# A change to a kernel

A Trainium2 kernel in raw Bass. Each change is traced through the code before it is run; then its result is given, and at the end why.

## The inputs

From the reference program:

~~~python
kernel_name = 'mk_hybrid_d1_jaxref_r8_0edd76'
~~~

The reference program's inputs, by name, type and shape:

~~~text
L0_attn_a_hidden_states: float32 [4, 512, 512]
L0_attn_a_Wqkv: float32 [512, 544]
L0_attn_a_Wo: float32 [512, 512]
L0_attn_b_wq: float32 [512, 4096]
L0_attn_b_wk: float32 [512, 1024]
L0_attn_b_wv: float32 [512, 1024]
L0_attn_b_wo: float32 [4096, 512]
L0_ffn_c1_w: float32 [16, 512]
L0_ffn_c2_w: float32 [1792, 16]
L0_ffn_w1: float32 [1792, 512]
L0_ffn_w2t: float32 [1792, 512]
~~~

## The kernel

This version passes the check below. Parts that the changes do not touch are left out, as marked.

~~~python
from contextlib import ExitStack
import concourse.bass as bass
import numpy as np
from concourse import mybir
F32 = mybir.dt.float32
F32R = mybir.dt.float32r
BF16 = mybir.dt.bfloat16
ALU = mybir.AluOpType
ACT = mybir.ActivationFunctionType
AX = mybir.AxisListType
P = 128
NB, S, D = 4, 512, 512
DT = D // P
# ... lines 14 to 22 left out
def f32(ap):
    return ap.bitcast(F32)
def sb_in(nc, stack):
    return lambda name, shape, dt=F32: stack.enter_context(nc.sbuf_tensor(name, shape, dt))
def ps_in(nc, stack):
    return lambda name, shape, dt=F32: stack.enter_context(nc.psum_tensor(name, shape, dt))
def sem_in(nc, tag=""):
    return lambda name: nc.alloc_semaphore(name=tag + name)
def load_x(nc, x, xt, ident):
    with ExitStack() as st:
        sb, ps, sem = sb_in(nc, st), ps_in(nc, st), sem_in(nc)
        rows = sb("x_rows", [P, NB, ST, D])
        pt = [ps(f"x_turned{i}", [P, DT, P]) for i in range(8)]
        landed = [sem(f"x_landed{b}") for b in range(NB)]
# ... lines 37 to 39 left out
        block = st.enter_context(nc.Block())
        @block.sync
        def _(e):
            for b in range(NB):
                e.dma_start(rows[:, b], xv[b]).then_inc(landed[b], 16)
        @block.tensor
        def _(e):
            for n in range(NB * ST):
                b, t = divmod(n, ST)
                if t == 0:
                    e.wait_ge(landed[b], 16)
                if n >= 8:
                    e.wait_ge(kept[n % 2], n // 2 - 3)
                for d in range(DT):
                    mm = e.transpose(pt[n % 8][:, d], rows[:, b, t, d * P:(d + 1) * P], ident[:, :])
                mm.then_inc(turned, 1)
# ... lines 56 to 59 left out
        def _(e):
            for n in range(0, NB * ST, 2):
                keep(e, n, e.tensor_copy)
        @block.scalar
        def _(e):
            for n in range(1, NB * ST, 2):
                keep(e, n, e.copy)
def store_x(nc, out, xt, ident):
    with ExitStack() as st:
        sb, ps, sem = sb_in(nc, st), ps_in(nc, st), sem_in(nc)
# ... lines 70 to 75 left out
        block = st.enter_context(nc.Block())
        @block.tensor
        def _(e):
            for n in range(NB * ST):
                if n >= 8:
                    e.wait_ge(kept[n % 2], n // 2 - 3)
                for d in range(DT):
                    mm = e.transpose(pt[n % 8][:, d * P:(d + 1) * P], xt[:, d, n * P:(n + 1) * P], ident[:, :])
                mm.then_inc(turned, 1)
# ... lines 85 to 88 left out
        def _(e):
            for n in range(0, NB * ST, 2):
                keep(e, n, e.tensor_copy)
        @block.scalar
        def _(e):
            for n in range(1, NB * ST, 2):
                keep(e, n, e.copy)
        @block.sync
        def _(e):
            for n in range(0, NB * ST, 2):
                e.wait_ge(kept[0], n // 2 + 1)
                e.wait_ge(kept[1], n // 2 + 1)
                e.dma_start(ov[:, n:n + 2], rows[:, n:n + 2]).then_inc(stored, 16)
            e.wait_ge(stored, 16 * NB * ST // 2)
class Chain:
    def __init__(self, e, sem, before=0):
        self.e, self.sem, self.before, self.n = e, sem, before, 0
# ... lines 106 to 109 left out
def ffn(nc, tag, drams, xt, consts):
    c1_w, c2_w, w1, w2t = drams
    ident, identb, ones, rev = consts
    with ExitStack() as st:
        sb, ps, sem = sb_in(nc, st), ps_in(nc, st), sem_in(nc)
# ... lines 115 to 118 left out
        c1h, c1l = (sb(f"{tag}c1_{x}", [P, DT, CROWS], F32R) for x in ("high", "low"))
        c2s = sb(f"{tag}c2_stacked", [CROWS, INTER], F32R)
        zh, zl = (sb(f"{tag}z_{x}", [P, DT, S], F32R) for x in ("high", "low"))
# ... lines 122 to 132 left out
        hh, hl = (sb(f"{tag}hidden_{x}", [P, 2, S], F32R) for x in ("high", "low"))
# ... lines 134 to 155 left out
        cleared, c_in = sem(f"{tag}c_rows_cleared"), sem(f"{tag}c_landed")
        w1_in = [sem(f"{tag}w1_landed{i}") for i in range(len(groups))]
        w2_in = [sem(f"{tag}w2_landed{i}") for i in range(NCH)]
        turned, w_high, w_low = (sem(f"{tag}weights_{x}") for x in ("turned", "high_ready", "low_ready"))
# ... lines 160 to 179 left out
        def use(it, what, i=0):
            n = BEFORE.index(what) if it is None else order.index((what, i)) + len(BEFORE)
            return n % 2, (0 if it is None else it * HALF) + n // 2 + 1
        def aux_write(e, it, what, i=0):
# ... lines 184 to 187 left out
        def aux_read(e, it, what, i=0):
# ... lines 189 to 191 left out
        def aux_done(e, it, what, i=0):
# ... lines 193 to 204 left out
        block = st.enter_context(nc.Block())
        @block.sync
        def _(e):
            e.wait_ge(cleared, 3)
            for r in range(CROWS // 32):
                rows = slice(32 * r, 32 * r + RANK)
                e.dma_start(c1r[rows, :], c1_w).then_inc(c_in, 16)
                for half in range(2):
                    e.dma_start(c2r[half][:, :, rows], c2_w.rearrange("(h t p) r -> h p t r", h=2, p=P)[half])\
                        .then_inc(c_in, 16)
            w1v = w1.rearrange("(t p) (d k) -> t p d k", p=P, k=P)
            for i, (g, n) in enumerate(groups):
                for t in range(g, g + n):
                    e.dma_start(w1_raw[:, :, t * P:(t + 1) * P], w1v[t]).then_inc(w1_in[i], 16)
            w2v = w2t.rearrange("(t p) d -> p t d", p=P)
            for i in range(NCH):
                e.dma_start(w2_raw[:, 2 * i:2 * i + 2], w2v[:, 2 * i:2 * i + 2]).then_inc(w2_in[i], 16)
        @block.tensor
        def _(e):
# ... lines 224 to 248 left out
            def var(it):
# ... lines 250 to 332 left out
            e.wait_ge(w_low, len(jobs))
            loop(e, body)
        @block.vector
        def _(e):
            def centre(it):
                bank, free = aux_read(e, it, "mean")
                e.tensor_tensor(zf[:, :, :], xt[:, :, bass.ts(batch_after(it), S)],
                                bank[:, :].unsqueeze(1).broadcast_to([P, DT, S]), ALU.subtract).then_inc(free, 1)
# ... lines 341 to 350 left out
            def low_z(it):
                for d in range(DT):
                    e.wait_ge(zh_ready, of_ln(it, DT) + d + 1)
                    e.tensor_tensor(zl[:, d], zf[:, d], f32(zh[:, d]), ALU.subtract).then_inc(zl_ready, 1)
            def stack_t(it):
                e.wait_ge(t_high, of_ln(it, 1) + 1)
                bank, free = aux_read(e, it, "T")
                e.tensor_tensor(ts[32:64, :], bank[32:64, :], f32(ts[32:64, :]), ALU.subtract).then_inc(free, 1)
# ... lines 359 to 403 left out
            def low_weights(which):
                for j in which:
                    _, _, src, lo, hi = places(j)
                    e.wait_ge(w_high, j + 1)
                    e.tensor_tensor(lo, src, f32(hi), ALU.subtract).then_inc(w_low, 1)
# ... lines 409 to 422 left out
        def _(e):
# ... lines 424 to 437 left out
            def high_z(it):
# ... lines 439 to 441 left out
                for d in range(DT):
                    e.copy(zh[:, d], zf[:, d]).then_inc(zh_ready, 1)
            def high_w2(i):
                e.wait_ge(w2_in[i], 16)
                e.copy(w2h[:, 2 * i:2 * i + 2], w2_raw[:, 2 * i:2 * i + 2]).then_inc(w2_high, 1)
            def high_t(it):
                bank, _ = aux_read(e, it, "T")
                e.copy(ts[:, :], bank[0:CROWS, :]).then_inc(t_high, 1)
            def body(it, first):
                for c in range(NCH):
# ... lines 452 to 455 left out
                    for j in (2 * c, 2 * c + 1):
                        e.wait_ge(h_masked, it * IT + j + 3)
                        e.wait_ge(h_used, it * IT + j + 1)
                        e.copy(hh[:, j % 2], hm[:, :]).then_inc(hh_ready, 1)
# ... lines 460 to 471 left out
            def high_weights(which):
                for j in which:
                    src, hi, _, _, _ = places(j)
                    e.wait_ge(turned, j + 1)
                    e.copy(hi, src).then_inc(w_high, 1)
# ... lines 477 to 489 left out
        def _(e):
            def sum_x(it, chain):
                if it is not None:
                    e.wait_ge(z_ready, it + 1)
                    if not first_batch(it):
                        e.wait_ge(acc_added, it - 1)
                here = xt[:, :, bass.ts(batch_after(it), S)]
                chain(e.tensor_tensor(tmp[2][:, :], here[:, 0], here[:, 1], ALU.add))
                chain(e.tensor_tensor(tmp[2][:, :], tmp[2][:, :], here[:, 2], ALU.add))
                e.tensor_tensor(tmp[2][:, :], tmp[2][:, :], here[:, 3], ALU.add).then_inc(x_summed, 1)
            def sum_squares(it, n):
                e.wait_ge(sq_ready, of_ln(it, DT) + n + 2)
                if n:
                    e.wait_ge(sq_added, of_ln(it, 3) + n)
                e.tensor_tensor(tmp[2][:, :], tmp[0][:, :] if n == 0 else tmp[2][:, :], tmp[(n + 1) % 2][:, :],
                                ALU.add).then_inc(sq_added, 1)
            def low_hidden(it, j):
                e.wait_ge(hh_ready, it * IT + j + 1)
                e.tensor_tensor(hl[:, j % 2], hm[:, :], f32(hh[:, j % 2]), ALU.subtract).then_inc(hl_ready, 1)
            def body(it, first):
                sum_x(it, Chain(e, pool_step, it * 2 + 2))
                for c in range(NCH):
                    low_hidden(it, 2 * c)
                    low_hidden(it, 2 * c + 1)
                    if first and c + 1 < NCH:
                        low_w2(c + 1)
                    if c == 2:
                        sum_squares(it, 0)
                    if c == 3:
                        sum_squares(it, 1)
                        sum_squares(it, 2)
            def low_w2(i):
                e.wait_ge(w2_high, i + 1)
                e.tensor_tensor(w2l[:, 2 * i:2 * i + 2], w2_raw[:, 2 * i:2 * i + 2], f32(w2h[:, 2 * i:2 * i + 2]), ALU.subtract).then_inc(w2_low, 1)
            e.memset(c1r, 0.0).then_inc(cleared, 1)
            for x in c2r:
                e.memset(x, 0.0).then_inc(cleared, 1)
            sum_x(None, Chain(e, pool_step))
            for n in range(3):
                sum_squares(None, n)
            low_w2(0)
            loop(e, body)
AH, AD = 32, 16
PAIRS = AH // 2
HG = AH // 4
KV = 48
VROWS = 80
R_QHI, R_QLO, R_BIAS, R_MAX, R_QHI2, R_ZERO = 0, 16, 32, 38, 40, 56
# ... lines 538 to 585 stand in the diff
    wqkv, wo = drams
    with ExitStack() as st:
        sb, ps, sem = sb_in(nc, st), ps_in(nc, st), sem_in(nc)
        q_dram = nc.dram_tensor("a_q_stacked", [2, 64, PAIRS, S], F32).ap()
        k_dram = nc.dram_tensor("a_k_stacked", [2, P, S], F32).ap()
        o_dram = nc.dram_tensor("a_out_parts", [NB, 2, AH * AD, S], F32).ap()
        sums_dram, inv_dram = (nc.dram_tensor(f"a_exp_{x}", [NB, AH, S], F32).ap() for x in ("sums", "inverses"))
        wh, wl = (sb(f"a_wq_{x}", [P, DT, AH * AD], F32R) for x in ("high", "low"))
        wkvh, wkvl = (sb(f"a_wkv_{x}", [P, DT, KV], F32R) for x in ("high", "low"))
        woh, wol = (sb(f"a_wo_{x}", [P, DT, D], F32R) for x in ("high", "low"))
        ka = [sb(f"a_keys{i}", [P, S], F32R) for i in range(2)]
        kan = [sb(f"a_keys_next{i}", [P, S], F32R) for i in range(2)]
        vs, vn = sb("a_values", [P, ST, VROWS], F32R), sb("a_values_next", [P, ST, VROWS], F32R)
# ... lines 599 to 606 stand in the diff
        tmp = [sb(f"a_ln_tmp{i}", [P, S]) for i in range(3)]
        pf = sb("a_probs", [P, 4, S])
        ph, pl = (sb(f"a_probs_{x}", [P, 4, S], F32R) for x in ("high", "low"))
        ot = sb("a_out", [VROWS, 2, 2, 4, P])
        qsh, qsl = (sb(f"a_q_part_{x}", [P, 2, S], F32R) for x in ("high", "low"))
        kxh, kxl = (sb(f"a_k_part_{x}", [KV, S], F32R) for x in ("high", "low"))
        vt = sb("a_v_by_dim", [AD, S])
        at = zf[:, 0:3]
        sums = sb("a_sums_tile", [P, AH * S // P])
        ath, atl = (sb(f"a_out_{x}", [P, DT, S], F32R) for x in ("high", "low"))
        mx = sb("a_max", [P, 2, AH])
        mh, ml = (sb(f"a_minus_max_{x}", [AH, 2, P], F32R) for x in ("high", "low"))
        mbank = [ps(f"a_max_scores{i}", [P, S]) for i in range(2)]
        sbank = [ps(f"a_scores{i}", [P, S]) for i in range(2)]
        obank = [ps(f"a_o_sum{i}", [P, S]) for i in range(2)]
        misc = [ps(f"a_misc{i}", [P, S]) for i in range(2)]
        names = ("max_full", "max_read", "scores_full", "exp_done", "low_by_vector", "low_by_pool", "pv_done", "o_copied",
# ... lines 624 to 633 stand in the diff
        prepare = [("KV", 0), ("Vt", 0)] + [("Q", m) for m in range(DT)]
        small = {MEAN: ("mean", 0), VAR: ("var", 0)}
        small |= {KEYS + 2 * n: x for n, x in enumerate(prepare)}
        small |= {OUT + 18 + 3 * d: ("Wo", d) for d in range(DT)}
        small |= {n: ("mT", qt) for n, qt in zip(TURNS, range(2, ST + 2))}
        searches = [(0, 17, 2), (19, 41, 3), (43, 56, 4), (58, 73, 5)]
# ... lines 640 to 645 stand in the diff
                self.small = {k: x for k, x in sorted(small.items())
                              if not (first and x[0] == "Wo") and not (last and x in ahead_only)}
# ... lines 648 to 701 left out
        block = st.enter_context(nc.Block())
        @block.tensor
        def _(e):
# ... lines 705 to 712 left out
            def small_product(b, kind, i):
# ... lines 714 to 729 left out
                elif kind == "mT":
                    step, par = step_of(b, i)
                    e.wait_ge(s["max_read"], (step + 1) * AH)
# ... lines 733 to 739 left out
            def max_scores(b, qt, j):
                step, _ = step_of(b, qt)
# ... lines 742 to 747 left out
                wait(e, s["max_read"], step * AH + j - 1)
# ... lines 749 to 769 left out
            def weigh(b, g):
# ... lines 771 to 774 left out
                for x in (ph, pl):
                    mm = e.matmul(obank[hg % 2][0:VROWS, :], vs[:, kt, :], x[:, g % 4, :], start=kt == 0 and x is ph,
                                  stop=kt == qt and x is pl)
                mm.then_inc(s["pv_done"], 1)
            def body(b):
                for kind, *x in b.steps():
                    if kind != "read":
# ... lines 782 to 787 stand in the diff
            batches(e, body)
            for d in range(DT):
                small_product(Finish(), "Wo", d)
        @block.vector
        def _(e):
            def read_small(b, kind, i, chain):
# ... lines 794 to 797 left out
                elif kind == "var":
                    e.wait_ge(misc_full[k], n)
                    e.tensor_scalar(tmp[0][:, :], bank[:, :], LN_EPS, None, ALU.add).then_inc(free, 1)
                elif kind == "KV":
                    e.wait_ge(s["kv_high"], b.ahead() + 1)
                    e.scalar_tensor_tensor(kxl[32:KV, :], bank[32:KV, :], AD ** -0.5, f32(kxh[32:KV, :]), ALU.mult,
                                           ALU.subtract).then_inc(s["kv_low"], 1)
                    e.wait_ge(s["kv_low"], b.ahead() + 1)
                    e.sem_inc(free, 1)
                elif kind == "Vt":
                    e.wait_ge(s["v_high"], b.ahead() + 1)
                    e.tensor_tensor(vn[:, :, 32:32 + AD], bank[:, 0:ST * AD].rearrange("p (t d) -> p t d", t=ST),
                                    f32(vn[:, :, 0:AD]), ALU.subtract).then_inc(s["v_low"], 1)
                    e.wait_ge(s["v_low"], b.ahead() + 1)
                    e.sem_inc(free, 1)
                elif kind == "Q":
                    e.wait_ge(s["q_high"], b.ahead() * DT + i + 1)
                    e.tensor_tensor(qsl[:, i % 2], bank[:, :], f32(qsh[:, i % 2]), ALU.subtract).then_inc(s["q_low"], 1)
                    e.wait_ge(s["q_low"], b.ahead() * DT + i + 1)
                    e.sem_inc(free, 1)
                elif kind == "mT":
                    step, par = step_of(b, i)
                    e.wait_ge(s["m_high"], step + 1)
                    e.scalar_tensor_tensor(ml[:, par], bank[0:AH, 0:P], -1.0, f32(mh[:, par]), ALU.mult,
                                           ALU.subtract).then_inc(s["m_low"], 1)
# ... lines 823 to 828 left out
            def centre(b, d):
# ... lines 830 to 835 left out
                e.tensor_tensor(zf[:, d], xt[:, d, bass.ts(0 if b.it is None else b.it + 1, S)], misc[k][:, :],
                                ALU.subtract).then_inc(s["centred"], 1)
# ... lines 838 to 847 left out
            def find_max(b, qt, j):
                step, par = step_of(b, qt)
                pair, half = divmod(j, 2)
                e.wait_ge(s["max_full"], step * AH + j + 1)
# ... lines 852 to 855 left out
                                ALU.max).then_inc(s["max_read"], 1)
            def low_probs(b, g):
# ... lines 858 to 871 stand in the diff
                e.wait_ge(s["k_landed"], 96 * (b.it + 1))
                wait(e, s["pv_done"], b.it * UB)
                e.tensor_copy(ka[0][:, :], kan[0][:, :]).then_inc(s["keys_kept"], 1)
                e.tensor_copy(ka[1][:, :], kan[1][:, :]).then_inc(s["keys_kept"], 1)
                e.wait_ge(s["v_low"], b.it + 1)
                e.tensor_copy(vs[:, :, :], vn[:, :, :]).then_inc(s["keys_kept"], 1)
            def body(b):
                chain = Chain(e, s["dve_step"], 3 if b.first else b.it * 7 - 1)
                keep_keys(b)
                for kind, *x in b.steps():
                    if kind == "max":
                        find_max(b, *x)
                    elif kind == "scores":
# ... lines 885 to 892 left out
                        if not b.first:
                            if g == 8:
                                invert_sums(b.it - 1)
                            if OUT <= g < OUT + OUT_STEP * DT and (g - OUT) % OUT_STEP == 0:
                                out_tile((b.it - 1) * DT + (g - OUT) // OUT_STEP, chain)
                            if OUT < g <= OUT + OUT_STEP * DT and (g - OUT) % OUT_STEP == 1:
                                m = (g - OUT) // OUT_STEP
                                low_out(m, (b.it - 1) * DT + m)
                    elif kind == "read":
                        read_small(b, *x, chain)
                    if kind == "scores" and x[0] % 4 == 2:
                        low_probs(b, x[0] - 1)
# ... lines 905 to 913 stand in the diff
                    if x[0] == "var":
# ... lines 915 to 926 stand in the diff
        def _(e):
            def read_small(b, kind, i):
                k, n = b.misc((kind, i))
                bank = misc[k]
                if kind == "var":
# ... lines 932 to 935 left out
                elif kind == "KV":
                    e.wait_ge(misc_full[k], n)
                    wait(e, s["k_landed"], 96 * b.ahead())
                    e.copy(vt[:, :], bank[0:AD, :]).then_inc(s["vt_copied"], 1)
                    e.activation(kxh[32:KV, :], bank[32:KV, :], ACT.Copy, scale=AD ** -0.5).then_inc(s["kv_high"], 1)
                elif kind == "Vt":
                    e.wait_ge(misc_full[k], n)
                    wait(e, s["keys_kept"], 3 * b.ahead())
                    e.copy(vn[:, :, 0:AD], bank[:, 0:ST * AD].rearrange("p (t d) -> p t d", t=ST)).then_inc(s["v_high"], 1)
                elif kind == "Q":
                    e.wait_ge(misc_full[k], n)
                    wait(e, q_stored[i % 2], 48 * (DT // 2 * b.ahead() + i // 2))
                    e.copy(qsh[:, i % 2], bank[:, :]).then_inc(s["q_high"], 1)
                elif kind == "mT":
# ... lines 950 to 952 left out
                    e.activation(mh[:, par], bank[0:AH, 0:P], ACT.Copy, scale=-1.0).then_inc(s["m_high"], 1)
# ... lines 954 to 958 left out
            def high_z(b, d):
                e.wait_ge(s["z_ready"], b.ahead() * DT + d + 1)
                e.copy(zh[:, d], zf[:, d]).then_inc(s["zh_ready"], 1)
# ... lines 962 to 969 left out
            def copy_out(b, g):
                group = b.it * ST * HG + group_end(g)
                hg = place(g)[1]
                e.wait_ge(s["pv_done"], b.it * UB + g + 1)
                if hg % 2 == 0:
# ... lines 975 to 981 stand in the diff
                for kind, *x in b.steps():
                    if kind == "scores":
# ... lines 984 to 990 left out
                        if not b.first and OUT <= g < OUT + OUT_STEP * DT and (g - OUT) % OUT_STEP == 0:
                            m = (g - OUT) // OUT_STEP
                            high_out(m, (b.it - 1) * DT + m)
                    elif kind == "pv" and group_end(x[0]) is not None:
                        copy_out(b, x[0])
                    elif kind == "small":
# ... lines 997 to 1003 stand in the diff
                    if x[0] == "var":
# ... lines 1005 to 1011 stand in the diff
                wait(e, s["z_ready"], b.ahead() * DT)
                here = xt[:, :, bass.ts(0 if b.it is None else b.it + 1, S)]
                chain(e.tensor_tensor(tmp[2][:, :], here[:, 0], here[:, 1], ALU.add))
                chain(e.tensor_tensor(tmp[2][:, :], tmp[2][:, :], here[:, 2], ALU.add))
                e.tensor_tensor(tmp[2][:, :], tmp[2][:, :], here[:, 3], ALU.add).then_inc(s["x_summed"], 1)
            def sum_squares(b, n):
                e.wait_ge(s["sq_ready"], b.ahead() * DT + n + 2)
                if n:
                    e.wait_ge(s["sq_added"], b.ahead() * 3 + n)
                e.tensor_tensor(tmp[2][:, :], tmp[0][:, :] if n == 0 else tmp[2][:, :], tmp[(n + 1) % 2][:, :],
                                ALU.add).then_inc(s["sq_added"], 1)
            def low_z(b, d):
                e.wait_ge(s["zh_ready"], b.ahead() * DT + d + 1)
                e.tensor_tensor(zl[:, d], zf[:, d], f32(zh[:, d]), ALU.subtract).then_inc(s["zl_ready"], 1)
            def low_probs(b, g):
                e.wait_ge(s["exp_done"], b.it * UB + g + 1)
                e.tensor_tensor(pl[:, g % 4], pf[:, g % 4], f32(ph[:, g % 4]), ALU.subtract)\
                    .then_inc(s["low_by_pool"], 1)
            def body(b):
                if not b.last:
                    sum_x(b, Chain(e, s["pool_step"], b.it * 2 + 2))
                for kind, *x in b.steps():
                    if kind == "scores":
                        g = x[0]
                        if g % 4 != 1:
                            low_probs(b, g)
                        if b.last:
                            continue
                        if g in (MEAN + 4, MEAN + 6, MEAN + 7):
                            sum_squares(b, (MEAN + 4, MEAN + 6, MEAN + 7).index(g))
# ... lines 1042 to 1050 stand in the diff
        @block.sync
        def _(e):
            def send_keys(b):
                e.wait_ge(s["kv_low"], b.ahead() + 1)
                wait(e, s["keys_kept"], 3 * b.ahead())
                for half in range(2):
                    for row, part in ((R_QHI, kxh), (R_QLO, kxh), (R_QHI2, kxl)):
                        r = 64 * half + row
                        e.dma_start(f32(kan[half][r:r + AD, :]), f32(part[32:KV, :])).then_inc(s["k_landed"], 16)
# ... lines 1060 to 1068 left out
            def load_queries(b, t, used=True):
                if used:
                    e.wait_ge(s["scores_full"], b.it * UB + unit_base(t + 1))
                e.dma_start(f32(qa[:, :, t * P:(t + 1) * P]),
                            q_dram[:, :, :, t * P:(t + 1) * P].rearrange("a r h t -> (a r) h t")).then_inc(q_landed[t], 16)
# ... lines 1074 to 1085 left out
            def store_out(b, g):
                qt, hg, _ = place(g)
                tile = hg // 2
                e.wait_ge(s["o_copied"], b.it * ST * HG + group_end(g) + 1)
                for c in range(2):
                    to = o_dram[bass.ds(b.it, 1), c, tile * P:(tile + 1) * P, qt * P:(qt + 1) * P]\
                        .rearrange("b (h d) q -> d (b h) q", d=AD)
                    e.dma_start(to, ot[32 * c:32 * c + AD, tile % 2].rearrange("p a h q -> p (a h) q"))\
# ... lines 1094 to 1096 left out
            def load_sums(b):
                for k in range(2):
                    e.wait_ge(o_stored[k], 48 * 2 * ST * (b + 1))
                e.dma_start(sums[:, :], sums_dram[bass.ds(b, 1)].rearrange("b h (c q) -> (b h c) q", c=ST))\
                    .then_inc(s["sums_landed"], 16)
            def store_inverses(b):
# ... lines 1103 to 1118 stand in the diff
                        g = x[0]
                        if g == 2:
                            load_sums(b.it - 1)
                        if g == 14:
                            store_inverses(b.it - 1)
                        if OUT - 6 <= g < OUT + OUT_STEP * DT - 6 and (g - OUT + 6) % OUT_STEP == 0:
                            load_out(b.it - 1, (g - OUT + 6) // OUT_STEP)
# ... lines 1126 to 1133 left out
                    if x[0] == "KV":
# ... lines 1135 to 1138 left out
                            queries_stored(b)
                            load_queries(b, 0)
                            load_queries(b, 1)
# ... lines 1142 to 1148 stand in the diff
            for t in range(ST):
                load_queries(first, t, used=False)
            send_max(first, ST)
            send_max(first, ST + 1)
            batches(e, body)
# ... lines 1154 to 1160 stand in the diff
SM_SCALE = HD ** -0.5
HALF = HD // 2
UNITS = 2 * GRP
BELOW_ALL = -3.0e38
def window_attention(nc, drams, xt, consts, tables):
    ident, ones = consts[0], consts[2]
    cos, sin, mask = tables
    wq, wk, wv, wo = drams
    with ExitStack() as st:
        sb, ps, sem = sb_in(nc, st), ps_in(nc, st), sem_in(nc)
        yh, yl = (sb(f"y_{x}", [P, DT, 2 * S], F32R) for x in ("high", "low"))
        wqh, wql = (sb(f"wq_{x}", [P, DT, GRP * HD], F32R) for x in ("high", "low"))
        wkvh, wkvl = (sb(f"wkv_{x}", [P, 2, DT, HD], F32R) for x in ("high", "low"))
        woh, wol = (sb(f"wo_{x}", [P, GRP, D], F32R) for x in ("high", "low"))
        wq_raw, wkv_raw = sb("wq_raw", [P, DT, 2 * HD]), sb("wkv_raw", [P, 2, DT, HD])
        wo_raw = sb("wo_raw", [P, GRP, D])
        qh, ql = (sb(f"q_{x}", [P, 2, S], F32R) for x in ("high", "low"))
        kh, kl = (sb(f"k_{x}", [P, 2, S], F32R) for x in ("high", "low"))
        vh, vl = (sb(f"v_{x}", [P, 2, ST, HD], F32R) for x in ("high", "low"))
# ... lines 1180 to 1189 left out
        oh, ol = (sb(f"o_{x}", [P, 2, GRP, S], F32R) for x in ("high", "low"))
        pth, ptl = (sb(f"probs_turned_{x}", [P, ST * 2 * P - P], F32R) for x in ("high", "low"))
# ... lines 1192 to 1202 left out
        raw_in = {n: sem(f"b_{n}_raw_landed") for n in ("wo", "wkv", "wq")}
        w_high, w_low = ({n: sem(f"b_{n}_{x}_ready") for n in ("wo", "wkv", "wq")} for x in ("high", "low"))
# ... lines 1205 to 1223 left out
        def groups(e, before, body, after=None):
# ... lines 1225 to 1238 left out
        block = st.enter_context(nc.Block())
        @block.sync
        def _(e):
            def load_qkv(g, it):
                e.wait_ge(w_low["wkv"], it)
                cols = bass.ds(g * HD, HD)
                for i, w in enumerate((wk, wv)):
                    e.dma_start(wkv_raw[:, i], w[:, cols].rearrange("(t p) n -> p t n", p=P)).then_inc(raw_in["wkv"], 16)
                for two in range(GRP // 2):
                    e.wait_ge(w_low["wq"], it * GRP + 2 * two)
                    e.dma_start(wq_raw[:, :, :], wq[:, bass.ds((g * GRP + 2 * two) * HD, 2 * HD)]
                                .rearrange("(t p) n -> p t n", p=P)).then_inc(raw_in["wq"], 16)
            def load_wo(g, it):
                e.wait_ge(w_low["wo"], it * DT)
                e.dma_start(wo_raw[:, :, :], wo[bass.ds(g * GRP * HD, GRP * HD), :]
                            .rearrange("(t p) n -> p t n", p=P)).then_inc(raw_in["wo"], 16)
            def before(pair):
                load_qkv(0, pair * KVH)
                load_wo(0, pair * KVH)
            def body(pair, g, it, first, last):
                if not last:
                    load_qkv(g + 1, it + 1)
                    load_wo(g + 1, it + 1)
            groups(e, before, body)
        @block.tensor
        def _(e):
# ... lines 1265 to 1279 left out
            def project(it, kind, n):
                k, count = bank_of(it, kind, n)
                e.wait_ge(ring_free[k], count - 1)
                if kind == "Q":
                    i, b = n % GRP, n // GRP % 2
                    e.wait_ge(w_low["wq"], it * GRP + (GRP if n >= UNITS else 0) + i + 1)
                    w = [x[:, :, head(i)] for x in (wqh, wql)]
                elif kind in "KV":
                    b = n % 2
                    e.wait_ge(w_low["wkv"], it + (1 if n >= 2 else 0) + 1)
# ... lines 1290 to 1329 left out
            def project_out(it, u):
# ... lines 1331 to 1333 left out
                if half == 0:
                    e.wait_ge(w_low["wo"], it * DT + d + 1)
# ... lines 1336 to 1373 left out
        def _(e):
            def centre(pair, half):
                e.wait_ge(ln_mean, pair * 2 + half + 1)
                for d in range(DT):
                    e.tensor_tensor(zf[:, half, d], xt[:, d, bass.ts(pair * 2 + half, S)], mean_bank[half],
                                    ALU.subtract).then_inc(ln_centred, 1)
            def normalise_rows(pair, half, chain):
# ... lines 1381 to 1389 left out
                for d in range(DT):
                    e.wait_ge(ln_yh, (pair * 2 + half) * DT + d + 1)
                    e.tensor_tensor(yl[:, d, half * S:(half + 1) * S], zf[:, half, d],
                                    f32(yh[:, d, half * S:(half + 1) * S]), ALU.subtract).then_inc(ln_yl, 1)
# ... lines 1394 to 1409 left out
            def rope(it, kind, n):
                k, count = bank_of(it, kind, n)
                slot, r = rope_of(it, kind, n)
                e.wait_ge(ring_full[k], count)
# ... lines 1414 to 1417 left out
            def low_values(it, n):
                k, count = bank_of(it, "N", n)
                e.wait_ge(v_high, it * 2 + n + 1)
                bank = ring[k][:, :].rearrange("p (t d) -> p t d", t=ST)
                e.tensor_tensor(vl[:, n % 2], bank, f32(vh[:, n % 2]), ALU.subtract).then_inc(v_low, 1)
                e.wait_ge(v_low, it * 2 + n + 1)
                e.sem_inc(ring_free[k], 1)
            def low_probs(it, u):
                e.wait_ge(pt_high, it * UNITS + u + 1)
                e.tensor_tensor(ptl[:, :], pt[:, 0:(2 * ST - 1) * P], f32(pth[:, :]), ALU.subtract).then_inc(pt_low, 1)
            def low_out(it, u):
                e.wait_ge(o_high, it * UNITS + u + 1)
                slot = u // GRP, u % GRP
                e.tensor_tensor(ol[:, slot[0], slot[1]], obank[:, :], f32(oh[:, slot[0], slot[1]]), ALU.subtract)\
                    .then_inc(o_low, 1)
# ... lines 1433 to 1476 left out
        def _(e):
# ... lines 1478 to 1505 left out
            def keep_values(it, n):
                k, count = bank_of(it, "V", n)
# ... lines 1508 to 1511 left out
            def high_values(it, n):
                k, count = bank_of(it, "N", n)
# ... lines 1514 to 1577 left out
        def _(e):
            def rope(it, kind, n):
                slot, r = rope_of(it, kind, n)
                k, count = bank_of(it, kind, n)
                e.wait_ge(ring_free[k], count)
                e.tensor_tensor(ra[:, slot], ra[:, slot], rb[:, slot], ALU.add).then_inc(roped, 1)
                e.wait_ge(rope_high, r)
                hi, lo = [x[:, n % 2] for x in ((qh, ql) if kind == "Q" else (kh, kl))]
                e.tensor_tensor(lo, ra[:, slot], f32(hi), ALU.subtract).then_inc(rope_low, 1)
            def split(name, it, lo, raw, hi):
                e.wait_ge(w_high[name], it + 1)
                e.tensor_tensor(lo, raw, f32(hi), ALU.subtract).then_inc(w_low[name], 1)
            def split_wq(it, i):
                split("wq", it * GRP + i, wql[:, :, head(i)], wq_raw[:, :, head(i % 2)], wqh[:, :, head(i)])
            def before(pair):
                split("wkv", pair * KVH, wkvl[:, :], wkv_raw[:, :], wkvh[:, :])
                for i in range(GRP):
                    split_wq(pair * KVH, i)
                for kind, n in FIRST:
                    if kind in "QK":
                        rope(pair * KVH - 1, kind, n)
            def body(pair, g, it, first, last):
                for u in range(UNITS):
                    for kind, n in prepare(u, last):
                        if kind in "QK":
                            rope(it, kind, n)
                    if u < DT:
                        cols = slice(u * P, (u + 1) * P)
                        split("wo", it * DT + u, wol[:, :, cols], wo_raw[:, :, cols], woh[:, :, cols])
                    if u == 4 and not last:
                        split("wkv", it + 1, wkvl[:, :], wkv_raw[:, :], wkvh[:, :])
                    if 3 <= u <= 6 and not last:
                        split_wq(it + 1, u - 3)
            e.sem_inc(rope_low, 2)
            groups(e, before, body)
# ... lines 1613 to 1615 left out
def alibi_rows():
    slope = ((2.0 ** -0.25) ** np.arange(1, AH + 1, dtype=np.float64)).astype(np.float32).reshape(2, PAIRS, 1)
    pos = np.arange(S, dtype=np.float32)
    high = rounded(slope)
# ... lines 1620 to 1626 left out
    for half in range(2):
# ... lines 1628 to 1631 left out
def constants():
# ... lines 1633 to 1639 left out
    after = np.where(k > q, -1.0e30, 0.0).astype(np.float32)
    q_rows, k_rows = alibi_rows()
    return {"q_rows": q_rows, "k_rows": k_rows, "after": after, "before": np.tile(after.T, (1, 4)),
            "cos": np.concatenate([cos, cos]), "sin": np.concatenate([sin, -sin]), "window": window, "eye": eye, "ones": np.full((P, P), 1.0 / D, np.float32), "rank": np.ascontiguousarray(rank)}
def load_constants(nc, st, ins):
    sb, sem = sb_in(nc, st), sem_in(nc)
    ident, ones, rank = sb("ident", [P, P]), sb("ones", [P, P]), sb("rank", [P, SPARSE])
    identb, rankb = sb("identb", [P, P], BF16), sb("rankb", [P, SPARSE], BF16)
    landed = sem("constants_landed")
    with nc.Block() as block:
        @block.sync
        def _(e):
            for to, name in ((ident, "eye"), (ones, "ones"), (rank, "rank")):
                e.dma_start(to[:, :], ins[name]).then_inc(landed, 16)
        @block.vector
        def _(e):
            e.wait_ge(landed, 48)
            e.tensor_copy(identb[:, :], ident[:, :])
            e.tensor_copy(rankb[:, :], rank[:, :])
    return ident, identb, ones, rankb
def load_tables(nc, st, ins):
    sb, sem = sb_in(nc, st), sem_in(nc)
    cos, sin, window = sb("cos_table", [P, S]), sb("sin_table", [P, S]), sb("window_mask", [P, 2 * P])
    landed = sem("tables_landed")
    with nc.Block() as block:
        @block.sync
        def _(e):
            for to, name in ((cos, "cos"), (sin, "sin"), (window, "window")):
                e.dma_start(to[:, :], ins[name]).then_inc(landed, 16)
            e.wait_ge(landed, 48)
    return cos, sin, window
def load_causal_masks(nc, st, ins):
    below, above = sb_in(nc, st)("below_mask", [P, P], BF16), sb_in(nc, st)("above_mask", [P, 4 * P], BF16)
    with ExitStack() as early:
        sb, landed = sb_in(nc, early), sem_in(nc)("causal_masks_landed")
        below_raw, above_raw = sb("below_raw", [P, P]), sb("above_raw", [P, 4 * P])
        with nc.Block() as block:
            @block.sync
            def _(e):
                e.dma_start(below_raw[:, :], ins["after"]).then_inc(landed, 16)
                e.dma_start(above_raw[:, :], ins["before"]).then_inc(landed, 16)
            @block.vector
            def _(e):
                e.wait_ge(landed, 32)
                e.tensor_copy(below[:, :], below_raw[:, :])
                e.tensor_copy(above[:, :], above_raw[:, :])
# ... lines 1686 to 1725 left out
~~~

## The check

Each version is built for the chip and then run in the instruction-level simulator with its race detector on. The run must end, and the outputs must be finite and agree with the reference within bounds. A version can fail by a data race, a semaphore race, a deadlock, NaN or inf, wrong values, a read of memory that it has not written, or a refusal by the build. The simulator fills memory that was never written with NaN and refuses most reads of bytes that still belong to an earlier tile. The race detector takes semaphore waits and drains, with what follows from them, as order. Queue order serves between TensorE's matmuls and transposes, except in the row-tile case below; on another engine it does not order a compute instruction's write after an earlier compute instruction's read, whatever the distance. It also counts as data races, when nothing orders them, two engines on one PSUM bank and 32-partition quadrant, reads included; two matmuls from different row tiles of one tiling mode into one bank and quadrant; and two Pool instructions in which different Q7 cores both read or both write the same 16 partitions, the cores being counted from each operand's start partition. A wait on an engine's compute instruction covers its earlier compute instructions. Most reads of SBUF or PSUM bytes last written under another tensor's name are refused, padding included.

## Change 1, to the kernel above

~~~diff
--- before.py
+++ after.py
@@ -538,48 +538,6 @@
 LAG = 3
 def unit_base(qt):
     return HG * qt * (qt + 1) // 2
-def load_attention_a(nc, drams, raw, parts, kan, vn):
-    wqkv, wo, q_rows, k_rows, q_dram, k_dram = drams
-    w_raw, wo_raw = raw
-    wh, wl, wkvh, wkvl, woh, wol = parts
-    with ExitStack() as st:
-        sem = sem_in(nc)
-        w_in, wo_in, q_in, k_in, k_back = (sem(f"a_load_{n}") for n in ("w", "wo", "q_rows", "k_rows", "k_back"))
-        cleared, high = sem("a_load_cleared"), sem("a_load_high")
-        NQ = AH * AD
-        splits = [(w_raw[:, :, 0:NQ], wh[:, :, :], wl[:, :, :]),
-                  (w_raw[:, :, NQ + AD:], wkvh[:, :, 0:AD], wkvl[:, :, 0:AD]),
-                  (w_raw[:, :, NQ:NQ + AD], wkvh[:, :, 32:KV], wkvl[:, :, 32:KV]),
-                  (wo_raw[:, :, :], woh[:, :, :], wol[:, :, :])]
-        block = st.enter_context(nc.Block())
-        @block.sync
-        def _(e):
-            e.dma_start(w_raw[:, :, :], wqkv.rearrange("(t p) n -> p t n", p=P)).then_inc(w_in, 16)
-            e.dma_start(wo_raw[:, :, :], wo.rearrange("(t p) n -> p t n", p=P)).then_inc(wo_in, 16)
-            e.dma_start(k_dram, k_rows).then_inc(k_in, 16)
-            e.dma_start(q_dram[:, R_BIAS:R_QHI2], q_rows[:, 0:8]).then_inc(q_in, 16)
-            e.dma_start(q_dram[:, R_ZERO:64], q_rows[:, 8:16]).then_inc(q_in, 16)
-            e.wait_ge(k_in, 16)
-            for half in range(2):
-                e.dma_start(f32(kan[half][:, :]), k_dram[half]).then_inc(k_back, 16)
-            e.wait_ge(k_back, 32)
-            e.wait_ge(q_in, 32)
-        @block.gpsimd
-        def _(e):
-            for x in (wkvh, wkvl):
-                e.memset(f32(x[:, :, AD:32]), 0.0)
-            e.memset(f32(vn[:, :, 0:64]), 0.0)
-            e.memset(f32(vn[:, :, 64:VROWS]), 1.0)
-        @block.scalar
-        def _(e):
-            for i, (raw, hi, _) in enumerate(splits):
-                e.wait_ge(w_in if i < 3 else wo_in, 16)
-                e.copy(hi, raw).then_inc(high, 1)
-        @block.vector
-        def _(e):
-            for i, (raw, hi, lo) in enumerate(splits):
-                e.wait_ge(high, i + 1)
-                e.tensor_tensor(lo, raw, f32(hi), ALU.subtract)
 def causal_attention(nc, drams, xt, consts, tables):
     ident, identb, ones = consts[:3]
     below, above, q_rows, k_rows = tables
@@ -599,8 +557,8 @@
         with ExitStack() as early:
             sbe = sb_in(nc, early)
             w_raw, wo_raw = sbe("a_wqkv_raw", [P, DT, AH * AD + 2 * AD]), sbe("a_wo_raw", [P, DT, D])
-            load_attention_a(nc, (wqkv, wo, q_rows, k_rows, q_dram, k_dram), (w_raw, wo_raw),
-                             (wh, wl, wkvh, wkvl, woh, wol), kan, vn)
+        with ExitStack() as late:
+            last_at = sb_in(nc, late)("a_last_out", [P, DT, 3, S])
         qa = sb("a_queries", [P, PAIRS, S], F32R)
         zh, zl = (sb(f"a_z_{x}", [P, DT, S], F32R) for x in ("high", "low"))
         zf = sb("a_z", [P, DT, S])
@@ -624,10 +582,12 @@
                  "misc_used", "m_high", "m_low", "kv_high", "kv_low", "vt_copied", "v_high", "v_low", "q_high", "q_low",
                  "k_landed", "keys_kept", "x_summed", "sq_ready", "sq_added", "centred", "seed", "z_ready", "zh_ready", "zl_ready",
                  "pool_step", "act_step", "dve_step", "at_ready", "at_high", "at_low", "wo_added", "out_landed",
-                 "sums_landed", "inv_ready", "inv_stored")
+                 "sums_landed", "inv_ready", "inv_stored",
+                 "w_in", "wo_in", "q_rows_in", "k_rows_in", "k_rows_back", "cleared", "w_high", "w_low")
         s = {n: sem(f"a_{n}") for n in names}
         misc_full, misc_free = [sem(f"a_misc_full{i}") for i in range(2)], [sem(f"a_misc_free{i}") for i in range(2)]
         q_stored = [sem(f"a_q_stored{i}") for i in range(2)]
+        last_landed = [sem(f"a_last_out_landed{m}") for m in range(DT)]
         q_landed = [sem(f"a_q_landed{t}") for t in range(ST)]
         m_landed, o_stored = [sem(f"a_m_landed{i}") for i in range(2)], [sem(f"a_o_stored{i}") for i in range(2)]
         MEAN, VAR, TURNS, KEYS, OUT, OUT_STEP = 1, 11, (18, 42, 57, 74), 23, 48, 5
@@ -640,6 +600,11 @@
         assert len(small) == 8 + 2 * DT
         ahead_only = {("mean", 0), ("var", 0), ("mT", 4), ("mT", 5), *prepare}
         BEFORE = [("mean", 0), ("var", 0), *prepare, ("mT", 4), ("mT", 5)]
+        NQ = AH * AD
+        splits = [(w_raw[:, :, 0:NQ], wh[:, :, :], wl[:, :, :]),
+                  (w_raw[:, :, NQ + AD:], wkvh[:, :, 0:AD], wkvl[:, :, 0:AD]),
+                  (w_raw[:, :, NQ:NQ + AD], wkvh[:, :, 32:KV], wkvl[:, :, 32:KV]),
+                  (wo_raw[:, :, :], woh[:, :, :], wol[:, :, :])]
         class Batch:
             def __init__(self, it, first=False, last=False):
                 self.it, self.first, self.last = it, first, last
@@ -782,6 +747,9 @@
                         {"scores": score, "max": max_scores, "pv": weigh, "small": small_product}[kind](b, *x)
             first = Batch(None)
             for x in BEFORE:
+                if x[0] == "KV":
+                    e.wait_ge(s["w_low"], len(splits))
+                    e.wait_ge(s["cleared"], 2)
                 for j in range(AH) if x[0] == "mT" else ():
                     max_scores(first, x[1], j)
                 small_product(first, *x)
@@ -858,14 +826,18 @@
                 e.wait_ge(s["exp_done"], b.it * UB + g + 1)
                 e.tensor_tensor(pl[:, g % 4], pf[:, g % 4], f32(ph[:, g % 4]), ALU.subtract)\
                     .then_inc(s["low_by_vector"], 1)
+            def low_weights(i):
+                raw, hi, lo = splits[i]
+                e.wait_ge(s["w_high"], i + 1)
+                e.tensor_tensor(lo, raw, f32(hi), ALU.subtract).then_inc(s["w_low"], 1)
             def invert_sums(b):
                 e.wait_ge(s["sums_landed"], 16 * (b + 1))
                 e.reciprocal(sums[:, :], sums[:, :]).then_inc(s["inv_ready"], 1)
-            def out_tile(count, chain):
-                e.wait_ge(s["out_landed"], 32 * (count + 1))
+            def out_tile(count, chain, at=at, landed=None):
+                e.wait_ge(landed or s["out_landed"], 32 * (1 if landed else count + 1))
                 chain(e.tensor_tensor(at[:, 0], at[:, 0], at[:, 1], ALU.add))
                 e.tensor_tensor(at[:, 0], at[:, 0], at[:, 2], ALU.mult).then_inc(s["at_ready"], 1)
-            def low_out(m, count):
+            def low_out(m, count, at=at):
                 e.wait_ge(s["at_high"], count + 1)
                 e.tensor_tensor(atl[:, m], at[:, 0], f32(ath[:, m]), ALU.subtract).then_inc(s["at_low"], 1)
             def keep_keys(b):
@@ -905,9 +877,14 @@
             first = Batch(None)
             chain = Chain(e, s["dve_step"])
             for x in BEFORE:
+                if x[0] == "Vt":
+                    e.wait_ge(s["cleared"], 4)
                 for j in range(AH) if x[0] == "mT" else ():
                     find_max(first, x[1], j)
                 read_small(first, *x, chain)
+                if x[0] == "var":
+                    for i in range(len(splits) - 1):
+                        low_weights(i)
                 for d in range(DT):
                     if x[0] == "mean":
                         centre(first, d)
@@ -915,12 +892,15 @@
                         if d == 0:
                             inverse_std(first, chain)
                         normalise(first, d)
+                if x[0] == "var":
+                    low_weights(3)
             batches(e, body)
             chain = Chain(e, s["dve_step"], 7 * NB - 4)
             invert_sums(NB - 1)
             for m in range(DT):
-                out_tile((NB - 1) * DT + m, chain)
-                low_out(m, (NB - 1) * DT + m)
+                out_tile((NB - 1) * DT + m, chain, last_at[:, m], last_landed[m])
+            for m in range(DT):
+                low_out(m, (NB - 1) * DT + m, last_at[:, m])
             for d in range(DT):
                 read_small(Finish(), "Wo", d, chain)
         @block.scalar
@@ -975,7 +955,11 @@
                     wait(e, o_stored[hg // 2 % 2], 48 * (b.it * 2 * ST + group_end(g) // 4))
                 e.copy(ot[:, hg // 2 % 2, hg % 2], obank[hg % 2][0:VROWS, :].rearrange("p (h q) -> p h q", h=4))\
                     .then_inc(s["o_copied"], 1)
-            def high_out(m, count):
+            def high_weights(i):
+                raw, hi, _ = splits[i]
+                e.wait_ge(s["wo_in" if i == 3 else "w_in"], 16)
+                e.copy(hi, raw).then_inc(s["w_high"], 1)
+            def high_out(m, count, at=at):
                 e.wait_ge(s["at_ready"], count + 1)
                 e.copy(ath[:, m], at[:, 0]).then_inc(s["at_high"], 1)
             def body(b):
@@ -997,7 +981,14 @@
                         read_small(b, *x)
             first = Batch(None)
             for x in BEFORE:
+                if x[0] == "Vt":
+                    e.wait_ge(s["cleared"], 4)
+                if x[0] == "var":
+                    for i in range(len(splits) - 1):
+                        high_weights(i)
                 read_small(first, *x)
+                if x[0] == "var":
+                    high_weights(3)
                 for d in range(DT):
                     if x[0] == "mean":
                         square(first, d)
@@ -1005,7 +996,7 @@
                         high_z(first, d)
             batches(e, body)
             for m in range(DT):
-                high_out(m, (NB - 1) * DT + m)
+                high_out(m, (NB - 1) * DT + m, last_at[:, m])
         @block.gpsimd
         def _(e):
             def sum_x(b, chain):
@@ -1042,9 +1033,13 @@
                         if VAR + 6 < g <= VAR + 6 + DT:
                             low_z(b, g - VAR - 7)
             first = Batch(None)
+            for x in (wkvh, wkvl):
+                e.memset(f32(x[:, :, AD:32]), 0.0).then_inc(s["cleared"], 1)
             sum_x(first, Chain(e, s["pool_step"]))
             for n in range(3):
                 sum_squares(first, n)
+            e.memset(f32(vn[:, :, 0:64]), 0.0).then_inc(s["cleared"], 1)
+            e.memset(f32(vn[:, :, 64:VROWS]), 1.0).then_inc(s["cleared"], 1)
             for d in range(DT):
                 low_z(first, d)
             batches(e, body)
@@ -1103,16 +1098,16 @@
                 e.wait_ge(s["inv_ready"], b + 1)
                 e.dma_start(inv_dram[bass.ds(b, 1)].rearrange("b h (c q) -> (b h c) q", c=ST), sums[:, :])\
                     .then_inc(s["inv_stored"], 16)
-            def load_out(b, m):
+            def load_out(b, m, at=at, landed=s["out_landed"]):
                 if m == 0:
                     e.wait_ge(s["inv_stored"], 16 * (b + 1))
-                else:
+                elif not isinstance(b, int) or b < NB - 1:
                     wait(e, s["at_low"], b * DT + m)
                 e.dma_start(at[:, 0:2, :], o_dram[bass.ds(b, 1), :, m * P:(m + 1) * P, :].rearrange("b c p t -> p (b c) t"))\
-                    .then_inc(s["out_landed"], 16)
+                    .then_inc(landed, 16)
                 heads = P // AD
                 e.dma_start(at[:, 2, :], inv_dram[bass.ds(b, 1), heads * m:heads * (m + 1)].rearrange("b h t -> (b h) t")
-                            .unsqueeze(1).broadcast_to([heads, AD, S])).then_inc(s["out_landed"], 16)
+                            .unsqueeze(1).broadcast_to([heads, AD, S])).then_inc(landed, 16)
             def body(b):
                 for kind, *x in b.steps():
                     if kind == "scores" and not b.first:
@@ -1142,7 +1137,17 @@
                 if not b.last:
                     load_queries(b, 3)
             first = Batch(None)
+            e.dma_start(w_raw[:, :, :], wqkv.rearrange("(t p) n -> p t n", p=P)).then_inc(s["w_in"], 16)
+            e.dma_start(k_dram, k_rows).then_inc(s["k_rows_in"], 16)
+            e.dma_start(wo_raw[:, :, :], wo.rearrange("(t p) n -> p t n", p=P)).then_inc(s["wo_in"], 16)
+            e.dma_start(q_dram[:, R_BIAS:R_QHI2], q_rows[:, 0:8]).then_inc(s["q_rows_in"], 16)
+            e.dma_start(q_dram[:, R_ZERO:64], q_rows[:, 8:16]).then_inc(s["q_rows_in"], 16)
+            e.wait_ge(s["k_rows_in"], 16)
+            for half in range(2):
+                e.dma_start(f32(kan[half][:, :]), k_dram[half]).then_inc(s["k_rows_back"], 16)
+            e.wait_ge(s["k_rows_back"], 32)
             send_keys(first)
+            e.wait_ge(s["q_rows_in"], 32)
             for m in range(DT):
                 send_queries(first, m)
             queries_stored(first)
@@ -1154,7 +1159,7 @@
             load_sums(NB - 1)
             store_inverses(NB - 1)
             for m in range(DT):
-                load_out(NB - 1, m)
+                load_out(NB - 1, m, last_at[:, m], last_landed[m])
 QH, KVH, HD = 32, 8, 128
 GRP = QH // KVH
 WINDOW = 128
~~~

### Trace

1. The hunks in order.
 - `load_attention_a` goes, and with it its block end, 7 semaphores, DMAs, memsets and splits.
 - The `early` scope now only allocates `w_raw`, `wo_raw`. A `late` scope allocates `last_at` [P,4,3,512].
 - 8 names join `s`, and `last_landed` adds 4. `splits` moves into the function.
 - Tensor: before "KV", waits for `w_low` 4 and `cleared` 2.
 - Vector: `low_weights`; `out_tile` and `low_out` take `at`; "Vt" waits for `cleared` 4; the tail is split into two loops over `last_at`.
 - Scalar: `high_weights`, `high_out` with `at`, and "Vt" waits for `cleared` 4.
 - Pool: four memsets, each with an increment.
 - Sync: `load_out` with `at` and `landed`; the constant loads come before `send_keys(first)`; the tail goes to `last_at`.

2. Which bytes do the closed scopes share? `w_raw` is 4*544*4 = 8704 bytes a partition and `wo_raw` is 8192, together 16896. `last_at` is 4*3*512*4 = 24576. The next allocation, `qa`, is 16*512*4 = 32768. With the freed space handed out again from the same place, all three lie inside `qa`; `zh`, `zl` and `zf` start beyond. The peak does not grow, because `qa` is larger than either.

3. Does a `qa` write meet a pending read of `w_raw` or `wo_raw`? The first `qa` writes are `load_queries(first, t, used=False)`, after `send_queries` and `queries_stored(first)`. Q's chain is: `low_weights(3)` waits `w_high` 4, so the scalar reads of both raw tiles are over. Its own increment makes `w_low` 4. Tensor holds at `e.wait_ge(s["w_low"], len(splits))` before KV, hence before Q. Then `misc_full`, `q_high`, `q_low` follow. The sending lines are left out, but the data they send is `qsh`/`qsl`, produced after that chain. The order holds. `load_queries` writes all 128 partitions ((a r) = 2*64) and each of the four 128-column slices, so no raw bytes remain to be read as `qa`.

4. Does `last_at` overwrite `qa` while scores still read it? Sync first does `load_sums(NB - 1)`, which waits for both `o_stored` at 48*2*4*4 = 1536. Those stores wait `o_copied`, whose copies wait `pv_done`. A wait on a TensorE instruction covers earlier ones, and the final group's weighing needs its probabilities, hence its scores. All `qa` readers of the last batch are done. The last batch also makes no maximum search for tiles 4 and 5, so no later maximum search reads `qa`, and the printed `load_queries(b, 3)` is under `if not b.last`.

5. The raw tiles' first readers: scalar's `high_weights(0)` waits `w_in` 16 after one full-tile DMA; i = 3 waits `wo_in` 16. The vector's reads follow `w_high`. Each semaphore has a single DMA, so 16 means all landed, as the Trainium skill's DMA page requires.

6. Could the splits lock the engines together? Scalar, on "var", runs `high_weights` 0, 1, 2 before its own `read_small`, needing only DMA. Vector, on "var", runs `read_small` (writing `tmp[0]`), then `low_weights` 0 to 2 needing `w_high` 1 to 3, then `inverse_std`. Scalar's `read_small` can therefore finish; its `high_weights(3)` needs `wo_in` only. Vector normalises, then `low_weights(3)` gets `w_high` 4. Tensor's mean and var precede its new waits. Pool's first two memsets depend on nothing; its vn memsets follow `sum_squares`, fed by scalar's `square` on "mean", before the splits. There is no cycle.

7. `cleared`: Pool alone adds 1 four times, in queue order. Value 2 means `wkvh` and `wkvl` columns 16:32 are zero; scalar and vector write only 0:16 and 32:48, so those writes are disjoint. Value 4 means `vn` is filled. Scalar then writes 0:16 and vector 32:48, both after their waits on 4. Vector's later copy of the whole `vn` to `vs` comes after the same wait, so the ones in 64:80 are ordered too. The skill's warning about Pool cores concerns one core reading what another wrote; these memsets all start at partition 0 and read nothing.

8. Keys and query rows: `k_rows_in` 16 precedes the read of `k_dram`; `k_rows_back` 32 (two DMAs) precedes `send_keys(first)`, whose 16-row writes overlay the same `kan` tiles. The row stores to `q_dram` cover 32:40 and 56:64. Sync waits for `q_rows_in` 32 before sending queries, so `load_queries` reads finished rows.

9. The tail: `load_out(3, m, ...)` has b = 3, an int equal to NB-1, so m > 0 skips `at_low`. Is a buffer reused without it? No: each m has its own `last_at[:, m]`. For m = 0 the wait on `inv_stored` 64 stays, and m = 1 to 3 follow it on sync. Earlier calls have b at most 2, or a register value, and keep the wait. Each m's two DMAs bring `last_landed[m]` to 32, and `out_tile` waits 32*1. Planes 0, 1 and 2 are thus written under the name `last_at` before being read.

10. Vector runs four `out_tile` calls, bringing `at_ready` from 12 to 16; scalar's `high_out` waits 13 to 16; `low_out` waits `at_high` 13 to 16. Scalar does not depend on `low_out`, so the separated loops progress. The chain starts at 24, with one step per tile: batch 3 starts at 3*7-1 = 20 and adds 4 out tiles, since the last batch has no inverse step. The count agrees. `ath` and `atl` hold the previous batch's data: Wo steps fall at 66 to 75 of the last batch, before its final weighing, and step 4's chain reaches both writers through `sums_landed` and `at_ready`.

11. Operands: Pool memsets write SBUF, vector subtracts start at partition 0 on both inputs, and scalar copies SBUF to SBUF. The net semaphore gain is 12 - 7 = 5; the total cannot be formed. Using a handle after its scope closes is left open, and no printed line tests it.

12. The riskiest access is the `qa` space shared by raw weights and `last_at`. The `w_low` wait before KV closes the first side and the `o_stored` waits in `load_sums` the second. No fault is found on the printed lines; the forecast is a pass, with the semaphore total and unseen helper lines as residual risk.

Verdict before the run: it passes the check (chance of passing: 84 in 100).

### Result

The version passed the check.

## Why change 1 passed

A near version failed with a semaphore race:

~~~text
SemaphoreRace: DVE (I-5597) waits for semaphore $137 a_out_landed >= 416, which can be met by SP (I-9023) (incremented it to 400), SP (I-9024) (incremented it to 416) and also by SP (I-9029) (incremented it to 496), SP (I-9030) (incremented it to 512): on hardware the wait may pass after either.
~~~

From that version to this one:

~~~diff
--- before.py
+++ after.py
@@ -588,4 +588,5 @@
         misc_full, misc_free = [sem(f"a_misc_full{i}") for i in range(2)], [sem(f"a_misc_free{i}") for i in range(2)]
         q_stored = [sem(f"a_q_stored{i}") for i in range(2)]
+        last_landed = [sem(f"a_last_out_landed{m}") for m in range(DT)]
         q_landed = [sem(f"a_q_landed{t}") for t in range(ST)]
         m_landed, o_stored = [sem(f"a_m_landed{i}") for i in range(2)], [sem(f"a_o_stored{i}") for i in range(2)]
@@ -833,6 +834,6 @@
                 e.wait_ge(s["sums_landed"], 16 * (b + 1))
                 e.reciprocal(sums[:, :], sums[:, :]).then_inc(s["inv_ready"], 1)
-            def out_tile(count, chain, at=at):
-                e.wait_ge(s["out_landed"], 32 * (count + 1))
+            def out_tile(count, chain, at=at, landed=None):
+                e.wait_ge(landed or s["out_landed"], 32 * (1 if landed else count + 1))
                 chain(e.tensor_tensor(at[:, 0], at[:, 0], at[:, 1], ALU.add))
                 e.tensor_tensor(at[:, 0], at[:, 0], at[:, 2], ALU.mult).then_inc(s["at_ready"], 1)
@@ -898,5 +899,5 @@
             invert_sums(NB - 1)
             for m in range(DT):
-                out_tile((NB - 1) * DT + m, chain, last_at[:, m])
+                out_tile((NB - 1) * DT + m, chain, last_at[:, m], last_landed[m])
             for m in range(DT):
                 low_out(m, (NB - 1) * DT + m, last_at[:, m])
@@ -1098,5 +1099,5 @@
                 e.dma_start(inv_dram[bass.ds(b, 1)].rearrange("b h (c q) -> (b h c) q", c=ST), sums[:, :])\
                     .then_inc(s["inv_stored"], 16)
-            def load_out(b, m, at=at):
+            def load_out(b, m, at=at, landed=s["out_landed"]):
                 if m == 0:
                     e.wait_ge(s["inv_stored"], 16 * (b + 1))
@@ -1104,8 +1105,8 @@
                     wait(e, s["at_low"], b * DT + m)
                 e.dma_start(at[:, 0:2, :], o_dram[bass.ds(b, 1), :, m * P:(m + 1) * P, :].rearrange("b c p t -> p (b c) t"))\
-                    .then_inc(s["out_landed"], 16)
+                    .then_inc(landed, 16)
                 heads = P // AD
                 e.dma_start(at[:, 2, :], inv_dram[bass.ds(b, 1), heads * m:heads * (m + 1)].rearrange("b h t -> (b h) t")
-                            .unsqueeze(1).broadcast_to([heads, AD, S])).then_inc(s["out_landed"], 16)
+                            .unsqueeze(1).broadcast_to([heads, AD, S])).then_inc(landed, 16)
             def body(b):
                 for kind, *x in b.steps():
@@ -1159,5 +1160,5 @@
             store_inverses(NB - 1)
             for m in range(DT):
-                load_out(NB - 1, m, last_at[:, m])
+                load_out(NB - 1, m, last_at[:, m], last_landed[m])
 QH, KVH, HD = 32, 8, 128
 GRP = QH // KVH
~~~

The place most easily broken is the tail's output loads. For the last batch `load_out` skips the `at_low` wait (`elif not isinstance(b, int) or b < NB - 1:`), so all four pairs of DMAs can be in flight together. Separate buffers `last_at[:, m]` keep the data apart, but the count needs separating too.

`last_landed[m]` does that: each semaphore receives two increments of 16, from the pair for its own m, and `out_tile` waits for `32 * (1 if landed else count + 1)`, that is 32, the full sum. No other increment can meet it.

In the near version all four pairs raised `a_out_landed`. Three earlier batches bring it to 3 * 4 * 32 = 384, so the tail's first wait is for 416. The message says that SP's I-9023 and I-9024 (to 400 and 416) can meet it, and also I-9029 and I-9030 (to 496 and 512). The latter are the last pair by their counts. With nothing ordering the pairs, a later pair's increments could satisfy the wait for tile 0. The rule comes from the message, and the Trainium skill's DMA page agrees: DMAs in flight that share a semaphore can fill one another's count, so where a wait takes less than their total, as the wait for 416 does, each in-flight slot needs its own.

On a chip. No chip run of this version is shown, and a pass in the simulator leaves that open.

The trace in hindsight. The forecast was right. Step 9 decided it: it saw that the `at_low` wait is skipped, that each m has its own buffer, and that two DMAs bring `last_landed[m]` to 32. It did not say why a shared count would fail, which the near version's message shows.



Step 3 rested partly on the left-out sending lines, and said so. Step 4 used left-out matmul and store lines for the chain to `o_stored`; its 48*2*4*4 = 1536 recounts. Step 2's placement of `last_at` inside `qa` assumes how the allocator reuses freed space. The pass settles, for the simulator, the doubts in step 11 about the semaphore total and using handles after their scope closes.

To carry over. When a change removes the wait between successive DMA loads so that several are in flight, and a wait takes less than the full sum of their increments, check that each load's semaphore, as well as its buffer, is its own, so that no later load's increments can meet an earlier wait.
